# A change to a kernel

A Trainium2 kernel in Tile for eight cores. Each change is traced through the code before it is run; then its result is given, and at the end why.

## The inputs

From the reference program:

~~~python
kernel_name = 'mk_conv_seq_d2_conv_nchw64_06bdce'
~~~

The reference program's inputs, by name, type and shape, before any split over the cores:

~~~text
x: bfloat16 [16, 64, 64, 64]
L0_conv_wq: bfloat16 [64, 64, 1, 1]
L0_conv_q_gamma: bfloat16 [64]
L0_conv_q_beta: bfloat16 [64]
L0_conv_q_mean: bfloat16 [64]
L0_conv_q_var: bfloat16 [64]
L0_conv_wk: bfloat16 [64, 64, 3, 3]
L0_conv_k_gamma: bfloat16 [64]
L0_conv_k_beta: bfloat16 [64]
L0_conv_k_mean: bfloat16 [64]
L0_conv_k_var: bfloat16 [64]
L0_conv_wv: bfloat16 [64, 64, 1, 1]
L0_conv_v_gamma: bfloat16 [64]
L0_conv_v_beta: bfloat16 [64]
L0_conv_v_mean: bfloat16 [64]
L0_conv_v_var: bfloat16 [64]
L0_conv_pos_h: bfloat16 [64, 3, 1]
L0_conv_pos_w: bfloat16 [64, 1, 3]
L0_conv_o_gamma: bfloat16 [64]
L0_conv_o_beta: bfloat16 [64]
L0_conv_o_mean: bfloat16 [64]
L0_conv_o_var: bfloat16 [64]
L1_conv_Wg: bfloat16 [32, 64]
L1_conv_bg: bfloat16 [32]
L1_conv_Wt: bfloat16 [32, 64]
L1_conv_bt: bfloat16 [32]
L1_conv_Wp: bfloat16 [32, 64]
L1_conv_bp: bfloat16 [32]
L1_conv_Ww: bfloat16 [64, 32]
L1_conv_bw: bfloat16 [64]
~~~

## The kernel

This version passes the check below.

~~~python
import ml_dtypes
import numpy as np
import concourse.bass as bass
import concourse.tile as tile
from concourse import mybir
BF = mybir.dt.bfloat16
F32 = mybir.dt.float32
ACT = mybir.ActivationFunctionType
ALU = mybir.AluOpType
AX = mybir.AxisListType
SHIFT = 24.0
EPS = 1e-5
def input_shard_spec():
    return {"x": (("core_a", "core_b", "hbm"), None, None, None)}
TL = [0, 1, 2, 3, 5, 6, 7, 8]
POOL_PV = (2, 8)
def _consts():
    ident = np.eye(128, dtype=np.float32)
    p = np.arange(128)
    ih = np.arange(16)
    m16 = ((p[:, None] // 64 == ih[None, :] // 8) & ((p[:, None] % 64) // 8 == ih[None, :] % 8)).astype(np.float32)
    z = np.zeros((128, 136), np.float32)
    z[p, 7 + 8 * (p % 16)] = 1.0
    sab = np.zeros((128, 2, 32), np.float32)
    sab[:, 0, :16] = m16
    sab[:, 1, 16:] = m16
    dsel = np.zeros((128, 2), np.float32)
    dsel[32, 0] = 1.0
    dsel[96, 1] = 1.0
    return np.concatenate([ident, m16, z, sab.reshape(128, 64), dsel], axis=1)
def kernel(tc, ins, outs):
    nc = tc.nc
    out = outs[0]
    g = {k.replace("L0_conv_", "").replace("L1_conv_", ""): v for k, v in ins.items()}
    cst_np = _consts()
    NCST = cst_np.shape[1]
    cst_d = nc.inline_tensor(cst_np.astype(ml_dtypes.bfloat16), name="consts")
    with (
        tc.sbuf_pool(name="cst", bufs=1) as cp,
        tc.sbuf_pool(name="big", bufs=1) as bp,
        tc.sbuf_pool(name="work", bufs=2) as wp,
        tc.sbuf_pool(name="pp", bufs=6) as ppool,
        tc.tile_pool(name="dr", bufs=1, space=bass.MemoryType.DRAM) as dp,
        nc.allow_low_precision(reason="bf16 attention weights"),
    ):
        x_sb = bp.tile([128, 4096], BF, name="x_sb")
        xsrc = g["x"].rearrange("b c h w -> (b c) (h w)")
        cst = cp.tile([128, NCST], BF, name="cst")
        wk_n = cp.tile([64, 64, 9], BF, name="wk_n")
        wqv_n = cp.tile([64, 2, 64], BF, name="wqv_n")
        par = cp.tile([32, 128], BF, name="par")
        wl = cp.tile([96, 64], BF, name="wl")
        wwn = cp.tile([64, 128], BF, name="wwn")
        nc.vector.memset(par[:], 0.0)
        nc.vector.memset(wwn[:], 0.0)
        names = [n + s for n in "qkvo" for s in ("_var", "_gamma", "_beta", "_mean")]
        def pload(eng, r, src, rep, n):
            eng.dma_start(
                out=par[r : r + 1, :].rearrange("p (r c) -> p r c", r=rep)[:, :, 0:n],
                in_=src.unsqueeze(0).unsqueeze(0).broadcast_to([1, rep, n]),
            )
        nc.scalar.dma_start(out=cst[:], in_=cst_d[:, :])
        nc.sync.dma_start(out=wk_n[:], in_=g["wk"].rearrange("o i a b -> o i (a b)"))
        for r, nm in enumerate(names):
            pload(nc.gpsimd if r % 4 < 2 else nc.sync, r, g[nm][:], 2, 64)
        for k, nm in enumerate(("wq", "wv")):
            nc.scalar.dma_start(out=wqv_n[:, k, :], in_=g[nm].rearrange("o i a b -> o (i a b)"))
        for k in range(4):
            nc.sync.dma_start(out=x_sb[:, 1024 * k : 1024 * k + 1024], in_=xsrc[:, 1024 * k : 1024 * k + 1024])
        pload(nc.gpsimd, 16, g["bt"][:], 4, 32)
        pload(nc.gpsimd, 17, g["bw"][:], 2, 64)
        pload(nc.gpsimd, 24, g["bg"][:], 2, 32)
        for k, nm in enumerate(("pos_h", "pos_w")):
            srcT = g[nm].rearrange("c a b -> (a b) c")
            for r in range(2):
                nc.sync.dma_start(out=par[18 + 3 * k : 21 + 3 * k, 64 * r : 64 * r + 64], in_=srcT)
        for k, nm in enumerate(("Wt", "Wp", "Wg")):
            nc.sync.dma_start(out=wl[32 * k : 32 * k + 32, :], in_=g[nm][:, :])
        nc.sync.dma_start(out=wwn[:, 0:32], in_=g["Ww"][:, :])
        ident = cst[:, 0:128]
        m16 = cst[:, 128:144]
        zsel = cst[:, 144:280]
        sab = cst[:, 280:344].rearrange("p (a k) -> p a k", a=2)
        dsel = cst[:, 344:346]
        kE = bp.tile([128, 66, 66], BF, name="kE")
        vE = bp.tile([128, 66, 66], BF, name="vE")
        kO = bp.tile([128, 66, 64], BF, name="kO")
        vO = bp.tile([128, 66, 64], BF, name="vO")
        for t in (kE, vE):
            nc.vector.memset(t[:, 0, :], 0.0)
            nc.vector.memset(t[:, 65, :], 0.0)
            nc.vector.memset(t[:, 1:65, 0:1], 0.0)
            nc.vector.memset(t[:, 1:65, 65:66], 0.0)
        for t in (kO, vO):
            nc.vector.memset(t[:, 0, :], 0.0)
            nc.vector.memset(t[:, 65, :], 0.0)
        q = [bp.tile([128, 512], BF, name=f"q{c}") for c in range(8)]
        xm = [bp.tile([128, 512], BF, name=f"xm{c}") for c in range(8)]
        th = [bp.tile([128, 512], BF, name=f"th{c}") for c in range(8)]
        fi = [bp.tile([128, 512], BF, name=f"fi{c}") for c in range(8)]
        gt = [bp.tile([128, 4, 2, 64], BF, name=f"gt{c}") for c in range(8)]
        rdall = bp.tile([128, 8, 64], BF, name="rdall")
        for c in range(8):
            nc.gpsimd.memset(gt[c][:, :, :, 32:64], 0.0)
            nc.gpsimd.memset(gt[c][:, :, :, 32:33], 1.0)
        with (
            tc.psum_pool(name="l0", bufs=2) as l0p,
            tc.psum_pool(name="acc", bufs=2) as accp,
            tc.psum_pool(name="fp", bufs=2) as fpool,
        ):
            prm_ps = l0p.tile([128, 32], BF, tag="l0", name="prm_ps")
            nc.tensor.transpose(prm_ps[:], par[:], ident[:32, :32])
            prm = cp.tile([128, 32], F32, name="prm")
            nc.vector.tensor_copy(prm[:], prm_ps[:])
            pv4 = prm[:, 0:16].rearrange("p (n s) -> p n s", s=4)
            sd = cp.tile([128, 4], F32, name="sd")
            inv = cp.tile([128, 4], F32, name="inv")
            bia = cp.tile([128, 4], F32, name="bia")
            nc.vector.tensor_scalar(sd[:], pv4[:, :, 0], EPS, None, ALU.add)
            nc.scalar.activation(sd[:], sd[:], ACT.Sqrt)
            nc.vector.reciprocal(inv[:], sd[:])
            nc.vector.tensor_tensor(inv[:], inv[:], pv4[:, :, 1], ALU.mult)
            nc.vector.tensor_tensor(bia[:], inv[:], pv4[:, :, 3], ALU.mult)
            nc.vector.tensor_tensor(bia[:], pv4[:, :, 2], bia[:], ALU.subtract)
            nc.vector.tensor_tensor(inv[:, 2:3], inv[:, 2:3], inv[:, 3:4], ALU.mult)
            nc.vector.tensor_tensor(bia[:, 2:3], bia[:, 2:3], inv[:, 3:4], ALU.mult)
            wsc = cp.tile([64, 11, 2, 64], BF, name="wsc")
            wT = cp.tile([128, 11, 128], BF, name="wT")
            nc.gpsimd.memset(wT[:], 0.0)
            for r in range(2):
                nc.vector.tensor_scalar(wsc[:, 0:9, r, :], wk_n[:].rearrange("p c t -> p t c"), inv[0:64, 1:2], None, ALU.mult)
            nc.vector.tensor_scalar(wsc[:, 9], wqv_n[:, 0, :].unsqueeze(1).broadcast_to([64, 2, 64]), inv[0:64, 0:1], None, ALU.mult)
            nc.vector.tensor_scalar(wsc[:, 10], wqv_n[:, 1, :].unsqueeze(1).broadcast_to([64, 2, 64]), inv[0:64, 2:3], None, ALU.mult)
            for a, n in ((0, 6), (6, 5)):
                tp = l0p.tile([128, 8, 64], BF, tag="l0", name="tp")
                for k in range(n):
                    nc.tensor.transpose(tp[:, k, :], wsc[:, a + k].rearrange("p r c -> p (r c)"), ident[:64, :64])
                for i in range(2):
                    sl = slice(64 * i, 64 * i + 64)
                    nc.vector.tensor_copy(wT[sl, a : a + n, sl], tp[sl, :n, :])
            pos = cp.tile([128, 3, 3], F32, name="pos")
            posw = cp.tile([128, 9, 16], BF, name="posw")
            nc.vector.tensor_tensor(pos[:], prm[:, 18:21].unsqueeze(2).broadcast_to([128, 3, 3]), prm[:, 21:24].unsqueeze(1).broadcast_to([128, 3, 3]), ALU.add)
            nc.vector.tensor_tensor(posw[:], pos[:].rearrange("p a b -> p (a b)").unsqueeze(2).broadcast_to([128, 9, 16]), m16.unsqueeze(1).broadcast_to([128, 9, 16]), ALU.mult)
            posu = cp.tile([128, 8, 16], BF, name="posu")
            nc.vector.tensor_copy(posu[:, 0:4, :], posw[:, 0:4, :])
            nc.vector.tensor_copy(posu[:, 4:8, :], posw[:, 5:9, :])
            wld = cp.tile([96, 2, 64], BF, name="wld")
            wpr = cp.tile([128, 4, 128], BF, name="wpr")
            nc.gpsimd.memset(wpr[:], 0.0)
            nc.vector.tensor_copy(wld[:], wl[:].unsqueeze(1).broadcast_to([96, 2, 64]))
            nc.vector.tensor_copy(wwn[:, 64:96], wwn[:, 0:32])
            tp = l0p.tile([128, 8, 64], BF, tag="l0", name="tp")
            tpf = tp[:].rearrange("p a b -> p (a b)")
            nc.tensor.transpose(tpf[:, 0:96], wld[:].rearrange("p r c -> p (r c)"), ident[:96, :96])
            nc.tensor.transpose(tpf[:, 128:192], wwn[:], ident[:64, :64])
            for i in range(2):
                sl = slice(64 * i, 64 * i + 64)
                for k in range(2):
                    nc.vector.tensor_copy(
                        wpr[sl, k, sl].rearrange("p (r d) -> p r d", r=2), tpf[sl, 32 * k : 32 * k + 32].unsqueeze(1).broadcast_to([64, 2, 32])
                    )
                nc.vector.tensor_copy(wpr[sl, 2, 32 * i : 32 * i + 32], tpf[sl, 64:96])
                nc.vector.tensor_copy(wpr[sl, 3, sl], tpf[sl, 128:192])
            wtT, wpT, wgT, wwT = (wpr[:, k, :] for k in range(4))
            bgc = cp.tile([128, 1], BF, name="bgc")
            bwv = cp.tile([128, 1], F32, name="bwv")
            nc.vector.tensor_copy(bgc[:], prm[:, 24:25])
            bps = l0p.tile([128, 1], F32, tag="l0", name="bps")
            nc.tensor.matmul(bps[:], wwT, bgc[:], start=True, stop=True)
            nc.vector.tensor_tensor(bwv[:], bps[:], prm[:, 17:18], ALU.add)
            nsh = cp.tile([128, 1], F32, name="nsh")
            nc.vector.memset(nsh[:], -SHIFT)
            x3 = x_sb[:].rearrange("p (h w) -> p h w", w=64)
            def conv(c):
                r0 = 8 * c
                xs = x_sb[:, 512 * c : 512 * c + 512]
                kp = l0p.tile([128, 8, 64], F32, tag="l0", name="kp")
                order = [(1, 1)] + [(a, b) for a in range(3) for b in range(3) if (a, b) != (1, 1)]
                for n, (a, b) in enumerate(order):
                    lo, hi = r0 + a - 1, r0 + a + 7
                    o0 = max(0, -lo)
                    o1 = 8 - max(0, hi - 64)
                    c0, c1 = (1, 64) if b == 0 else ((0, 63) if b == 2 else (0, 64))
                    nc.tensor.matmul(
                        kp[:, o0:o1, c0:c1], wT[:, a * 3 + b, :], x3[:, lo + o0 : lo + o1, c0 + b - 1 : c1 + b - 1],
                        start=(n == 0), stop=(n == 8),
                    )
                nc.vector.tensor_scalar(kE[:, r0 + 1 : r0 + 9, 1:65], kp[:], bia[:, 1:2], 0.0, ALU.add, ALU.max)
                nc.gpsimd.tensor_copy(kO[:, r0 + 1 : r0 + 9, :], kE[:, r0 + 1 : r0 + 9, 1:65])
                qp = l0p.tile([128, 512], F32, tag="l0", name="qp")
                nc.tensor.matmul(qp[:], wT[:, 9, :], xs, start=True, stop=True)
                nc.vector.tensor_scalar(q[c][:], qp[:], bia[:, 0:1], 0.0, ALU.add, ALU.max)
                vp = l0p.tile([128, 8, 64], F32, tag="l0", name="vp")
                nc.tensor.matmul(vp[:], wT[:, 10, :], xs, start=True, stop=True)
                nc.scalar.activation(vE[:, r0 + 1 : r0 + 9, 1:65], vp[:], ACT.Identity, bias=bia[:, 2:3])
                nc.gpsimd.tensor_copy(vO[:, r0 + 1 : r0 + 9, :], vE[:, r0 + 1 : r0 + 9, 1:65])
            def win3(E, O, r0, dx, dy0=0, ndy=3):
                src = O if dx == 1 else E
                c0 = 0 if dx != 2 else 2
                v = src[:, r0 + dy0 : r0 + dy0 + 8, c0 : c0 + 64]
                rs = v.ap[1][0]
                return bass.AP(v.tensor, v.offset, [list(v.ap[0]), [rs, ndy], [rs, 8], [1, 64]])
            st = {}
            def logit(c):
                r0 = 8 * c
                qk = wp.tile([128, 9, 512], BF, name="qk")
                qk5 = qk[:].rearrange("p (a b) (h w) -> p a b h w", b=3, w=64)
                q3 = q[c][:].rearrange("p (h w) -> p h w", w=64).unsqueeze(1).broadcast_to([128, 3, 8, 64])
                for dx in range(3):
                    nc.vector.tensor_tensor(qk5[:, :, dx], win3(kE, kO, r0, dx), q3, ALU.mult)
                lg = l0p.tile([128, 512], F32, tag="l0", name="lg")
                for r in range(4):
                    nc.tensor.matmul(lg[32 * r : 32 * r + 32, :], posu[:, 2 * r : 2 * r + 2, :].rearrange("p a b -> p (a b)"), q[c][:], start=True, stop=False, skip_group_check=True, tile_position=(0, 32 * r))
                for b in range(2):
                    for r in range(4):
                        nc.tensor.matmul(lg[32 * r : 32 * r + 32, :], sab[:, b, :], qk[:, TL[2 * r + b], :], start=False, stop=(b == 1), skip_group_check=True, tile_position=(0, 32 * r))
                l4 = l0p.tile([16, 512], F32, tag="l0", name="l4")
                nc.tensor.matmul(l4[:], posw[:, 4, :], q[c][:], start=True, stop=False)
                nc.tensor.matmul(l4[:], m16, qk[:, 4, :], start=False, stop=True)
                P8 = wp.tile([128, 512], BF, name="P8")
                P1 = wp.tile([16, 512], BF, name="P1")
                nc.scalar.activation(P8[:], lg[:], ACT.Exp, bias=nsh[:])
                nc.scalar.activation(P1[:], l4[:], ACT.Exp, bias=nsh[:16, :])
                pd = dp.tile([10, 16, 512], BF, name=f"pd{c}")
                nc.sync.dma_start(out=pd[0:4].rearrange("t g n -> (t g) n"), in_=P8[0:64, :])
                nc.sync.dma_start(out=pd[5:9].rearrange("t g n -> (t g) n"), in_=P8[64:128, :])
                nc.sync.dma_start(out=pd[4], in_=P1[:])
                ab = wp.tile([128, 10, 512], BF, name="ab")
                den = l0p.tile([128, 64], F32, tag="l0", name="den")
                for s in range(8):
                    nc.tensor.matmul(den[:], zsel[:, 7 - s : 135 - s], P8[:, 64 * s : 64 * s + 64], start=(s == 0), stop=False)
                for s in range(8):
                    nc.tensor.matmul(den[:], zsel[0:16, 7 - s : 135 - s], P1[:, 64 * s : 64 * s + 64], start=False, stop=(s == 7))
                nc.vector.reciprocal(rdall[:, c, :], den[:])
                nc.sync.dma_start(out=pd[9].rearrange("g (s n) -> (g s) n", s=8), in_=rdall[:, c, :])
                abf = ab[:].rearrange("(g c) t n -> c g t n", c=8)
                for k in range(8):
                    nc.sync.dma_start(out=abf[k], in_=pd[:].rearrange("t g n -> g t n"))
                st[c] = (ab, ab[:, 9, :])
            def pvs(c):
                r0 = 8 * c
                ab, rb = st[c]
                ab5 = ab[:, 0:9, :].rearrange("p (a b) (h w) -> p a b h w", b=3, w=64)
                for t in POOL_PV:
                    dy, dx = divmod(t, 3)
                    nc.gpsimd.tensor_tensor(ab5[:, dy : dy + 1, dx], win3(vE, vO, r0, dx, dy, 1), ab5[:, dy : dy + 1, dx], ALU.mult)
                for dx in range(3):
                    dys = [dy for dy in range(3) if dy * 3 + dx not in POOL_PV]
                    d0, nd = dys[0], len(dys)
                    nc.vector.tensor_tensor(ab5[:, d0 : d0 + nd, dx], win3(vE, vO, r0, dx, d0, nd), ab5[:, d0 : d0 + nd, dx], ALU.mult)
                sm = l0p.tile([128, 512], F32, tag="l0", name="sm")
                ts_ = [t for t in (0, 3, 6, 1, 4, 7, 2, 5, 8) if t not in POOL_PV] + list(POOL_PV)
                for n, t in enumerate(ts_):
                    nc.tensor.matmul(sm[:], ident, ab[:, t, :], start=(n == 0), stop=(n == 8))
                xr = wp.tile([128, 512], F32, name="xr")
                nc.vector.tensor_tensor(xr[:], sm[:], rb, ALU.mult)
                nc.vector.tensor_scalar(xm[c][:], xr[:], bia[:, 3:4], 0.0, ALU.add, ALU.max)
            def proj(c):
                tps = l0p.tile([128, 512], F32, tag="l0", name="tps")
                nc.tensor.matmul(tps[:], wtT, xm[c][:], start=True, stop=True)
                nc.vector.tensor_scalar(th[c][:], tps[:], prm[:, 16:17], None, ALU.add)
                fps = l0p.tile([128, 512], F32, tag="l0", name="fps")
                nc.tensor.matmul(fps[:], wpT, xm[c][:], start=True, stop=True)
                nc.vector.tensor_copy(fi[c][:], fps[:])
                gp = l0p.tile([128, 4, 2, 32], F32, tag="l0", name="gp")
                for m in range(4):
                    nc.tensor.matmul(gp[:, m].rearrange("p a b -> p (a b)"), xm[c][:, 128 * m : 128 * m + 128], wgT[:, 0:64], start=True, stop=True)
                nc.vector.tensor_copy(gt[c][:, :, :, 0:32], gp[:])
            acc = {}
            pend = []
            def av(s):
                j, c, pr, Ps, first, last = s
                for k in range(2):
                    for i in range(2):
                        m = 2 * pr + k
                        nc.tensor.matmul(
                            acc[j][64 * i : 64 * i + 64, :], gt[c][:, m, i, :], Ps[i][:, k, :],
                            start=(first and m == 0), stop=(last and m == 3), skip_group_check=True,
                        )
            def step(j, c, pr, first, last):
                if first and pr == 0:
                    acc[j] = accp.tile([128, 512], F32, tag="acc", name="acc")
                Ps = []
                for i in range(2):
                    ft = fpool.tile([128, 2, 512], F32, tag="f", name="ft")
                    for k in range(2):
                        m = 2 * pr + k
                        rg = slice(32 * (2 * i + k), 32 * (2 * i + k) + 32)
                        nc.tensor.matmul(ft[:, k, :], fi[c][rg, 128 * m : 128 * m + 128], th[j][rg, :], start=True, stop=True)
                    pt = ppool.tile([128, 2, 512], BF, tag="p", name="pt")
                    nc.scalar.activation(pt[:], ft[:], ACT.Exp)
                    Ps.append(pt)
                pend.append((j, c, pr, Ps, first, last))
                if len(pend) > 1:
                    av(pend.pop(0))
            def flush():
                while pend:
                    av(pend.pop(0))
            def epi(j):
                Y = wp.tile([128, 512], BF, name="Y")
                nc.vector.tensor_copy(Y[:], acc[j][:])
                dps = l0p.tile([128, 4, 2], F32, tag="l0", name="dps")
                wps = l0p.tile([128, 4, 128], F32, tag="l0", name="wps")
                for m in range(4):
                    nc.tensor.matmul(dps[:, m, :], Y[:, 128 * m : 128 * m + 128], dsel, start=True, stop=True)
                    nc.tensor.matmul(wps[:, m, :], Y[:, 128 * m : 128 * m + 128], wwT, start=True, stop=True)
                rec = wp.tile([128, 4, 2], F32, name="rec")
                nc.vector.reciprocal(rec[:], dps[:])
                yT = wp.tile([128, 4, 2, 64], BF, name="yT")
                nc.vector.tensor_tensor(yT[:], wps[:].rearrange("p m (i o) -> p m i o", i=2), rec[:].unsqueeze(3).broadcast_to([128, 4, 2, 64]), ALU.mult)
                fin = l0p.tile([128, 512], F32, tag="l0", name="fin")
                nc.tensor.matmul(fin[:], ident, xm[j][:], start=True, stop=False)
                for m in range(4):
                    nc.tensor.matmul(fin[:, 128 * m : 128 * m + 128], yT[:, m].rearrange("p i o -> p (i o)"), ident, start=False, stop=(m == 3))
                yo = wp.tile([128, 512], BF, name="yo")
                nc.vector.tensor_scalar(yo[:], fin[:], bwv[:, 0:1], None, ALU.add)
                every = wp.tile([128, 8, 512], BF, name="every")
                with tc.collective(replica_groups=[list(range(8))], shared_outs=[every[:]], sems=1) as cc:
                    (recv,) = cc.sems
                    cc.remote_dma_broadcast_einops(every[:], yo[:], remote_sem=recv, repeat="R p f -> S p R f")
                    cc.wait_inc(recv, 16, acquire=[every[:]])
                nc.sync.dma_start(
                    out=out.rearrange("(r i) c h w -> (i c) r (h w)", i=2)[:, :, 512 * j : 512 * j + 512], in_=every[:]
                )
            for n in range(-3, 10):
                if 0 <= n < 8:
                    pvs(n)
                    proj(n)
                if 0 <= n + 1 < 8:
                    logit(n + 1)
                if 0 <= n + 3 < 8:
                    conv(n + 3)
                c = n - 1
                if 0 <= c < 8:
                    js = [0, 1] if c != 1 else [1, 0, 1]
                    for pr in range(2):
                        step(0, c, pr, c == 0, c == 7)
                    if c == 1:
                        for pr in range(2):
                            step(1, 0, pr, True, False)
                    if c >= 1:
                        for pr in range(2):
                            step(1, c, pr, False, c == 7)
            flush()
            epi(0)
            for j in range(2, 8):
                for c in range(8):
                    for pr in range(2):
                        step(j, c, pr, c == 0, c == 7)
                    if c == 1:
                        epi(j - 1)
            flush()
            epi(7)
~~~

## The check

Each version is built for the chip and then run in the instruction-level simulator with its race detector on. The run must end, and the outputs must be finite and agree with the reference within bounds. A version can fail by a data race, a semaphore race, a deadlock, NaN or inf, wrong values, a read of memory that it has not written, or a refusal by the build. The simulator fills memory that was never written with NaN and refuses most reads of bytes that still belong to an earlier tile. Tile gives a tile its slot at its first write; tiles of one tag take their slots in the order in which the code first writes them, while other ready work may be reordered; a deadlock over slots is found when the kernel is built.

## Change 1, to the kernel above

~~~diff
--- before.py
+++ after.py
@@ -103,12 +103,14 @@
         for c in range(8):
             nc.gpsimd.memset(gt[c][:, :, :, 32:64], 0.0)
             nc.gpsimd.memset(gt[c][:, :, :, 32:33], 1.0)
-        with (
-            tc.psum_pool(name="l0", bufs=2) as l0p,
-            tc.psum_pool(name="acc", bufs=2) as accp,
-            tc.psum_pool(name="fp", bufs=2) as fpool,
-        ):
-            prm_ps = l0p.tile([128, 32], BF, tag="l0", name="prm_ps")
+        with tc.psum_pool(name="ps", bufs=1) as psp:
+            cnt = {"l0": 0, "f1": 0, "f2": 0, "acc": 0}
+            def bank(b, shape, dtype, name):
+                return psp.tile(shape, dtype, name=name, tag=f"{name}_{b}", offset=2048 * b)
+            def l0t(shape, dtype, name):
+                cnt["l0"] += 1
+                return bank(cnt["l0"] % 2, shape, dtype, name)
+            prm_ps = l0t([128, 32], BF, "prm_ps")
             nc.tensor.transpose(prm_ps[:], par[:], ident[:32, :32])
             prm = cp.tile([128, 32], F32, name="prm")
             nc.vector.tensor_copy(prm[:], prm_ps[:])
@@ -132,7 +134,7 @@
             nc.vector.tensor_scalar(wsc[:, 9], wqv_n[:, 0, :].unsqueeze(1).broadcast_to([64, 2, 64]), inv[0:64, 0:1], None, ALU.mult)
             nc.vector.tensor_scalar(wsc[:, 10], wqv_n[:, 1, :].unsqueeze(1).broadcast_to([64, 2, 64]), inv[0:64, 2:3], None, ALU.mult)
             for a, n in ((0, 6), (6, 5)):
-                tp = l0p.tile([128, 8, 64], BF, tag="l0", name="tp")
+                tp = l0t([128, 8, 64], BF, "tp")
                 for k in range(n):
                     nc.tensor.transpose(tp[:, k, :], wsc[:, a + k].rearrange("p r c -> p (r c)"), ident[:64, :64])
                 for i in range(2):
@@ -150,7 +152,7 @@
             nc.gpsimd.memset(wpr[:], 0.0)
             nc.vector.tensor_copy(wld[:], wl[:].unsqueeze(1).broadcast_to([96, 2, 64]))
             nc.vector.tensor_copy(wwn[:, 64:96], wwn[:, 0:32])
-            tp = l0p.tile([128, 8, 64], BF, tag="l0", name="tp")
+            tp = l0t([128, 8, 64], BF, "tp")
             tpf = tp[:].rearrange("p a b -> p (a b)")
             nc.tensor.transpose(tpf[:, 0:96], wld[:].rearrange("p r c -> p (r c)"), ident[:96, :96])
             nc.tensor.transpose(tpf[:, 128:192], wwn[:], ident[:64, :64])
@@ -166,18 +168,19 @@
             bgc = cp.tile([128, 1], BF, name="bgc")
             bwv = cp.tile([128, 1], F32, name="bwv")
             nc.vector.tensor_copy(bgc[:], prm[:, 24:25])
-            bps = l0p.tile([128, 1], F32, tag="l0", name="bps")
+            bps = l0t([128, 1], F32, "bps")
             nc.tensor.matmul(bps[:], wwT, bgc[:], start=True, stop=True)
             nc.vector.tensor_tensor(bwv[:], bps[:], prm[:, 17:18], ALU.add)
             nsh = cp.tile([128, 1], F32, name="nsh")
             nc.vector.memset(nsh[:], -SHIFT)
             x3 = x_sb[:].rearrange("p (h w) -> p h w", w=64)
-            def conv(c):
-                r0 = 8 * c
-                xs = x_sb[:, 512 * c : 512 * c + 512]
-                kp = l0p.tile([128, 8, 64], F32, tag="l0", name="kp")
+            def convk(c, part):
+                r0 = 8 * c
+                if part == 0:
+                    st["kp"] = l0t([128, 8, 64], F32, "kp")
+                kp = st["kp"]
                 order = [(1, 1)] + [(a, b) for a in range(3) for b in range(3) if (a, b) != (1, 1)]
-                for n, (a, b) in enumerate(order):
+                for n, (a, b) in list(enumerate(order))[5 * part : 5 + 4 * part]:
                     lo, hi = r0 + a - 1, r0 + a + 7
                     o0 = max(0, -lo)
                     o1 = 8 - max(0, hi - 64)
@@ -186,14 +189,28 @@
                         kp[:, o0:o1, c0:c1], wT[:, a * 3 + b, :], x3[:, lo + o0 : lo + o1, c0 + b - 1 : c1 + b - 1],
                         start=(n == 0), stop=(n == 8),
                     )
-                nc.vector.tensor_scalar(kE[:, r0 + 1 : r0 + 9, 1:65], kp[:], bia[:, 1:2], 0.0, ALU.add, ALU.max)
+            def evac_relu(o, i, b, act):
+                if act:
+                    nc.scalar.activation(o, i, ACT.Relu, bias=b)
+                else:
+                    nc.vector.tensor_scalar(o, i, b, 0.0, ALU.add, ALU.max)
+            def convk_ev(c, act):
+                r0 = 8 * c
+                evac_relu(kE[:, r0 + 1 : r0 + 9, 1:65], st["kp"][:], bia[:, 1:2], act)
                 nc.gpsimd.tensor_copy(kO[:, r0 + 1 : r0 + 9, :], kE[:, r0 + 1 : r0 + 9, 1:65])
-                qp = l0p.tile([128, 512], F32, tag="l0", name="qp")
-                nc.tensor.matmul(qp[:], wT[:, 9, :], xs, start=True, stop=True)
-                nc.vector.tensor_scalar(q[c][:], qp[:], bia[:, 0:1], 0.0, ALU.add, ALU.max)
-                vp = l0p.tile([128, 8, 64], F32, tag="l0", name="vp")
-                nc.tensor.matmul(vp[:], wT[:, 10, :], xs, start=True, stop=True)
-                nc.scalar.activation(vE[:, r0 + 1 : r0 + 9, 1:65], vp[:], ACT.Identity, bias=bia[:, 2:3])
+            def convq(c, act):
+                qp = l0t([128, 512], F32, "qp")
+                nc.tensor.matmul(qp[:], wT[:, 9, :], x_sb[:, 512 * c : 512 * c + 512], start=True, stop=True)
+                evac_relu(q[c][:], qp[:], bia[:, 0:1], act)
+            def convv(c, act):
+                r0 = 8 * c
+                vp = l0t([128, 8, 64], F32, "vp")
+                nc.tensor.matmul(vp[:], wT[:, 10, :], x_sb[:, 512 * c : 512 * c + 512], start=True, stop=True)
+                vd = vE[:, r0 + 1 : r0 + 9, 1:65]
+                if act:
+                    nc.scalar.activation(vd, vp[:], ACT.Identity, bias=bia[:, 2:3])
+                else:
+                    nc.vector.tensor_scalar(vd, vp[:], bia[:, 2:3], None, ALU.add)
                 nc.gpsimd.tensor_copy(vO[:, r0 + 1 : r0 + 9, :], vE[:, r0 + 1 : r0 + 9, 1:65])
             def win3(E, O, r0, dx, dy0=0, ndy=3):
                 src = O if dx == 1 else E
@@ -202,22 +219,27 @@
                 rs = v.ap[1][0]
                 return bass.AP(v.tensor, v.offset, [list(v.ap[0]), [rs, ndy], [rs, 8], [1, 64]])
             st = {}
-            def logit(c):
-                r0 = 8 * c
-                qk = wp.tile([128, 9, 512], BF, name="qk")
-                qk5 = qk[:].rearrange("p (a b) (h w) -> p a b h w", b=3, w=64)
+            def qkp(c, dx):
+                r0 = 8 * c
+                if dx == 0:
+                    st["qk", c] = wp.tile([128, 9, 512], BF, name="qk")
+                qk5 = st["qk", c][:].rearrange("p (a b) (h w) -> p a b h w", b=3, w=64)
                 q3 = q[c][:].rearrange("p (h w) -> p h w", w=64).unsqueeze(1).broadcast_to([128, 3, 8, 64])
-                for dx in range(3):
-                    nc.vector.tensor_tensor(qk5[:, :, dx], win3(kE, kO, r0, dx), q3, ALU.mult)
-                lg = l0p.tile([128, 512], F32, tag="l0", name="lg")
+                nc.vector.tensor_tensor(qk5[:, :, dx], win3(kE, kO, r0, dx), q3, ALU.mult)
+            def logits(c):
+                qk = st["qk", c]
+                lg = l0t([128, 512], F32, "lg")
                 for r in range(4):
                     nc.tensor.matmul(lg[32 * r : 32 * r + 32, :], posu[:, 2 * r : 2 * r + 2, :].rearrange("p a b -> p (a b)"), q[c][:], start=True, stop=False, skip_group_check=True, tile_position=(0, 32 * r))
                 for b in range(2):
                     for r in range(4):
                         nc.tensor.matmul(lg[32 * r : 32 * r + 32, :], sab[:, b, :], qk[:, TL[2 * r + b], :], start=False, stop=(b == 1), skip_group_check=True, tile_position=(0, 32 * r))
-                l4 = l0p.tile([16, 512], F32, tag="l0", name="l4")
+                l4 = l0t([16, 512], F32, "l4")
                 nc.tensor.matmul(l4[:], posw[:, 4, :], q[c][:], start=True, stop=False)
                 nc.tensor.matmul(l4[:], m16, qk[:, 4, :], start=False, stop=True)
+                st["lg", c] = lg, l4
+            def lexp(c):
+                lg, l4 = st["lg", c]
                 P8 = wp.tile([128, 512], BF, name="P8")
                 P1 = wp.tile([16, 512], BF, name="P1")
                 nc.scalar.activation(P8[:], lg[:], ACT.Exp, bias=nsh[:])
@@ -226,129 +248,215 @@
                 nc.sync.dma_start(out=pd[0:4].rearrange("t g n -> (t g) n"), in_=P8[0:64, :])
                 nc.sync.dma_start(out=pd[5:9].rearrange("t g n -> (t g) n"), in_=P8[64:128, :])
                 nc.sync.dma_start(out=pd[4], in_=P1[:])
-                ab = wp.tile([128, 10, 512], BF, name="ab")
-                den = l0p.tile([128, 64], F32, tag="l0", name="den")
+                st["P", c] = P8, P1, pd
+            def dens(c):
+                P8, P1, pd = st["P", c]
+                den = l0t([128, 64], F32, "den")
                 for s in range(8):
                     nc.tensor.matmul(den[:], zsel[:, 7 - s : 135 - s], P8[:, 64 * s : 64 * s + 64], start=(s == 0), stop=False)
                 for s in range(8):
                     nc.tensor.matmul(den[:], zsel[0:16, 7 - s : 135 - s], P1[:, 64 * s : 64 * s + 64], start=False, stop=(s == 7))
-                nc.vector.reciprocal(rdall[:, c, :], den[:])
+                st["den", c] = den
+            def recips(c):
+                P8, P1, pd = st["P", c]
+                nc.vector.reciprocal(rdall[:, c, :], st["den", c][:])
                 nc.sync.dma_start(out=pd[9].rearrange("g (s n) -> (g s) n", s=8), in_=rdall[:, c, :])
+                ab = wp.tile([128, 10, 512], BF, name="ab")
                 abf = ab[:].rearrange("(g c) t n -> c g t n", c=8)
                 for k in range(8):
                     nc.sync.dma_start(out=abf[k], in_=pd[:].rearrange("t g n -> g t n"))
-                st[c] = (ab, ab[:, 9, :])
-            def pvs(c):
-                r0 = 8 * c
-                ab, rb = st[c]
-                ab5 = ab[:, 0:9, :].rearrange("p (a b) (h w) -> p a b h w", b=3, w=64)
+                st["ab", c] = ab
+            def pvp(c):
+                r0 = 8 * c
+                ab5 = st["ab", c][:, 0:9, :].rearrange("p (a b) (h w) -> p a b h w", b=3, w=64)
                 for t in POOL_PV:
                     dy, dx = divmod(t, 3)
                     nc.gpsimd.tensor_tensor(ab5[:, dy : dy + 1, dx], win3(vE, vO, r0, dx, dy, 1), ab5[:, dy : dy + 1, dx], ALU.mult)
-                for dx in range(3):
-                    dys = [dy for dy in range(3) if dy * 3 + dx not in POOL_PV]
-                    d0, nd = dys[0], len(dys)
-                    nc.vector.tensor_tensor(ab5[:, d0 : d0 + nd, dx], win3(vE, vO, r0, dx, d0, nd), ab5[:, d0 : d0 + nd, dx], ALU.mult)
-                sm = l0p.tile([128, 512], F32, tag="l0", name="sm")
-                ts_ = [t for t in (0, 3, 6, 1, 4, 7, 2, 5, 8) if t not in POOL_PV] + list(POOL_PV)
-                for n, t in enumerate(ts_):
-                    nc.tensor.matmul(sm[:], ident, ab[:, t, :], start=(n == 0), stop=(n == 8))
+            def pvd(c, dx):
+                r0 = 8 * c
+                ab5 = st["ab", c][:, 0:9, :].rearrange("p (a b) (h w) -> p a b h w", b=3, w=64)
+                dys = [dy for dy in range(3) if dy * 3 + dx not in POOL_PV]
+                d0, nd = dys[0], len(dys)
+                nc.vector.tensor_tensor(ab5[:, d0 : d0 + nd, dx], win3(vE, vO, r0, dx, d0, nd), ab5[:, d0 : d0 + nd, dx], ALU.mult)
+            sord = [t for t in (0, 3, 6, 1, 4, 7, 2, 5, 8) if t not in POOL_PV] + list(POOL_PV)
+            def sig(c, part):
+                if part == 0:
+                    st["sm"] = l0t([128, 512], F32, "sm")
+                for n, t in list(enumerate(sord))[5 * part : 5 + 4 * part]:
+                    nc.tensor.matmul(st["sm"][:], ident, st["ab", c][:, t, :], start=(n == 0), stop=(n == 8))
+            def xout(c):
                 xr = wp.tile([128, 512], F32, name="xr")
-                nc.vector.tensor_tensor(xr[:], sm[:], rb, ALU.mult)
+                nc.vector.tensor_tensor(xr[:], st["sm"][:], st["ab", c][:, 9, :], ALU.mult)
                 nc.vector.tensor_scalar(xm[c][:], xr[:], bia[:, 3:4], 0.0, ALU.add, ALU.max)
-            def proj(c):
-                tps = l0p.tile([128, 512], F32, tag="l0", name="tps")
+            def pth(c):
+                tps = l0t([128, 512], F32, "tps")
                 nc.tensor.matmul(tps[:], wtT, xm[c][:], start=True, stop=True)
                 nc.vector.tensor_scalar(th[c][:], tps[:], prm[:, 16:17], None, ALU.add)
-                fps = l0p.tile([128, 512], F32, tag="l0", name="fps")
+            def pfi(c):
+                fps = l0t([128, 512], F32, "fps")
                 nc.tensor.matmul(fps[:], wpT, xm[c][:], start=True, stop=True)
                 nc.vector.tensor_copy(fi[c][:], fps[:])
-                gp = l0p.tile([128, 4, 2, 32], F32, tag="l0", name="gp")
+            def pgt(c):
+                gp = l0t([128, 4, 2, 32], F32, "gp")
                 for m in range(4):
                     nc.tensor.matmul(gp[:, m].rearrange("p a b -> p (a b)"), xm[c][:, 128 * m : 128 * m + 128], wgT[:, 0:64], start=True, stop=True)
                 nc.vector.tensor_copy(gt[c][:, :, :, 0:32], gp[:])
             acc = {}
             pend = []
-            def av(s):
-                j, c, pr, Ps, first, last = s
-                for k in range(2):
+            def qk_exp(j, c, ms, i, ft, pt):
+                for k, m in enumerate(ms):
+                    rg = slice(32 * (2 * i + m % 2), 32 * (2 * i + m % 2) + 32)
+                    nc.tensor.matmul(ft[:, 512 * k : 512 * k + 512], fi[c][rg, 128 * m : 128 * m + 128], th[j][rg, :], start=True, stop=True)
+                nc.scalar.activation(pt, ft[:], ACT.Exp)
+            def av(u):
+                j, c, ms, Ps = u
+                for k, m in enumerate(ms):
                     for i in range(2):
-                        m = 2 * pr + k
                         nc.tensor.matmul(
-                            acc[j][64 * i : 64 * i + 64, :], gt[c][:, m, i, :], Ps[i][:, k, :],
-                            start=(first and m == 0), stop=(last and m == 3), skip_group_check=True,
+                            acc[j][64 * i : 64 * i + 64, :], gt[c][:, m, i, :], Ps[i][:, 512 * k : 512 * k + 512],
+                            start=(c == 0 and m == 0), stop=(c == 7 and m == 3), skip_group_check=True,
                         )
-            def step(j, c, pr, first, last):
-                if first and pr == 0:
-                    acc[j] = accp.tile([128, 512], F32, tag="acc", name="acc")
+            def unit(j, c, ms):
+                n = len(ms)
+                if j not in acc:
+                    if j < 3:
+                        acc[j] = bank(2 + j, [128, 512], F32, "acc")
+                    else:
+                        acc[j] = bank(2 + (j + 1) % 2, [128, 512], F32, "acc")
                 Ps = []
                 for i in range(2):
-                    ft = fpool.tile([128, 2, 512], F32, tag="f", name="ft")
-                    for k in range(2):
-                        m = 2 * pr + k
-                        rg = slice(32 * (2 * i + k), 32 * (2 * i + k) + 32)
-                        nc.tensor.matmul(ft[:, k, :], fi[c][rg, 128 * m : 128 * m + 128], th[j][rg, :], start=True, stop=True)
-                    pt = ppool.tile([128, 2, 512], BF, tag="p", name="pt")
-                    nc.scalar.activation(pt[:], ft[:], ACT.Exp)
+                    if n == 1:
+                        cnt["f1"] += 1
+                        ft = bank(5 + cnt["f1"] % 3, [128, 512], F32, "ft")
+                    else:
+                        cnt["f2"] += 1
+                        ft = bank(4 + 2 * (cnt["f2"] % 2), [128, 1024], F32, "fw")
+                    pt = ppool.tile([128, 512 * n], BF, tag=f"p{n}", name=f"pt{n}")
+                    qk_exp(j, c, ms, i, ft, pt[:])
                     Ps.append(pt)
-                pend.append((j, c, pr, Ps, first, last))
+                pend.append((j, c, ms, Ps))
                 if len(pend) > 1:
                     av(pend.pop(0))
             def flush():
                 while pend:
                     av(pend.pop(0))
-            def epi(j):
-                Y = wp.tile([128, 512], BF, name="Y")
-                nc.vector.tensor_copy(Y[:], acc[j][:])
-                dps = l0p.tile([128, 4, 2], F32, tag="l0", name="dps")
-                wps = l0p.tile([128, 4, 128], F32, tag="l0", name="wps")
-                for m in range(4):
-                    nc.tensor.matmul(dps[:, m, :], Y[:, 128 * m : 128 * m + 128], dsel, start=True, stop=True)
-                    nc.tensor.matmul(wps[:, m, :], Y[:, 128 * m : 128 * m + 128], wwT, start=True, stop=True)
-                rec = wp.tile([128, 4, 2], F32, name="rec")
-                nc.vector.reciprocal(rec[:], dps[:])
-                yT = wp.tile([128, 4, 2, 64], BF, name="yT")
-                nc.vector.tensor_tensor(yT[:], wps[:].rearrange("p m (i o) -> p m i o", i=2), rec[:].unsqueeze(3).broadcast_to([128, 4, 2, 64]), ALU.mult)
-                fin = l0p.tile([128, 512], F32, tag="l0", name="fin")
-                nc.tensor.matmul(fin[:], ident, xm[j][:], start=True, stop=False)
-                for m in range(4):
-                    nc.tensor.matmul(fin[:, 128 * m : 128 * m + 128], yT[:, m].rearrange("p i o -> p (i o)"), ident, start=False, stop=(m == 3))
-                yo = wp.tile([128, 512], BF, name="yo")
-                nc.vector.tensor_scalar(yo[:], fin[:], bwv[:, 0:1], None, ALU.add)
-                every = wp.tile([128, 8, 512], BF, name="every")
-                with tc.collective(replica_groups=[list(range(8))], shared_outs=[every[:]], sems=1) as cc:
-                    (recv,) = cc.sems
-                    cc.remote_dma_broadcast_einops(every[:], yo[:], remote_sem=recv, repeat="R p f -> S p R f")
-                    cc.wait_inc(recv, 16, acquire=[every[:]])
-                nc.sync.dma_start(
-                    out=out.rearrange("(r i) c h w -> (i c) r (h w)", i=2)[:, :, 512 * j : 512 * j + 512], in_=every[:]
-                )
-            for n in range(-3, 10):
-                if 0 <= n < 8:
-                    pvs(n)
-                    proj(n)
-                if 0 <= n + 1 < 8:
-                    logit(n + 1)
-                if 0 <= n + 3 < 8:
-                    conv(n + 3)
-                c = n - 1
-                if 0 <= c < 8:
-                    js = [0, 1] if c != 1 else [1, 0, 1]
-                    for pr in range(2):
-                        step(0, c, pr, c == 0, c == 7)
-                    if c == 1:
+            def epi_pieces(j):
+                s_ = {}
+                def e1():
+                    s_["Y"] = bp.tile([128, 512], BF, name=f"Y{j}")
+                    nc.vector.tensor_copy(s_["Y"][:], acc[j][:])
+                def e2():
+                    Y = s_["Y"]
+                    s_["d"] = dps = l0t([128, 4, 2], F32, "dps")
+                    s_["w"] = wps = l0t([128, 4, 128], F32, "wps")
+                    for m in range(4):
+                        nc.tensor.matmul(dps[:, m, :], Y[:, 128 * m : 128 * m + 128], dsel, start=True, stop=True)
+                        nc.tensor.matmul(wps[:, m, :], Y[:, 128 * m : 128 * m + 128], wwT, start=True, stop=True)
+                    rec = wp.tile([128, 4, 2], F32, name="rec")
+                    nc.vector.reciprocal(rec[:], dps[:])
+                    s_["yT"] = yT = wp.tile([128, 4, 2, 64], BF, name="yT")
+                    nc.vector.tensor_tensor(yT[:], wps[:].rearrange("p m (i o) -> p m i o", i=2), rec[:].unsqueeze(3).broadcast_to([128, 4, 2, 64]), ALU.mult)
+                def e3():
+                    yT = s_["yT"]
+                    fin = l0t([128, 512], F32, "fin")
+                    nc.tensor.matmul(fin[:], ident, xm[j][:], start=True, stop=False)
+                    for m in range(4):
+                        nc.tensor.matmul(fin[:, 128 * m : 128 * m + 128], yT[:, m].rearrange("p i o -> p (i o)"), ident, start=False, stop=(m == 3))
+                    yo = wp.tile([128, 512], BF, name="yo")
+                    nc.vector.tensor_scalar(yo[:], fin[:], bwv[:, 0:1], None, ALU.add)
+                    every = wp.tile([128, 8, 512], BF, name="every")
+                    with tc.collective(replica_groups=[list(range(8))], shared_outs=[every[:]], sems=1) as cc:
+                        (recv,) = cc.sems
+                        cc.remote_dma_broadcast_einops(every[:], yo[:], remote_sem=recv, repeat="R p f -> S p R f")
+                        cc.wait_inc(recv, 16, acquire=[every[:]])
+                    nc.sync.dma_start(
+                        out=out.rearrange("(r i) c h w -> (i c) r (h w)", i=2)[:, :, 512 * j : 512 * j + 512], in_=every[:]
+                    )
+                return [e1, e2, e3]
+            E = mybir.EngineType
+            with tc.manual_schedule(engines={E.PE, E.Activation, E.DVE}):
+                queue = []
+                def u():
+                    if queue:
+                        j, c, m = queue.pop(0)
+                        unit(j, c, [m])
+                for n in range(-2, 9):
+                    cv, lo, pv, pj = n + 2, n + 1, n, n - 1
+                    hc, hl, hp, hj = (0 <= z < 8 for z in (cv, lo, pv, pj))
+                    early = n < 1
+                    u()
+                    if hc:
+                        convk(cv, 0)
+                    if hj:
+                        xout(pj)
+                    u()
+                    if hc:
+                        convk(cv, 1)
+                    u()
+                    if hc:
+                        convk_ev(cv, early)
+                    if hj:
+                        pth(pj)
+                    u()
+                    if hj:
+                        pfi(pj)
+                    u()
+                    if hj:
+                        pgt(pj)
+                    if hl:
+                        qkp(lo, 0)
+                    if hj:
+                        js = range(min(pj, 2) + 1)
+                        for j in js:
+                            for c in ([pj] if j < pj or pj > 2 else range(pj + 1)):
+                                queue += [(j, c, m) for m in range(4)]
+                    u()
+                    if hc:
+                        convq(cv, early)
+                    if hl:
+                        qkp(lo, 1)
+                    u()
+                    if hc:
+                        convv(cv, early)
+                    if hl:
+                        qkp(lo, 2)
+                    u()
+                    if hl:
+                        logits(lo)
+                    u()
+                    if hl:
+                        lexp(lo)
+                    if hp:
+                        pvp(pv)
+                        pvd(pv, 0)
+                    u()
+                    if hl:
+                        dens(lo)
+                    if hp:
+                        pvd(pv, 1)
+                    if hl:
+                        recips(lo)
+                    u()
+                    if hp:
+                        pvd(pv, 2)
+                        sig(pv, 0)
+                    u()
+                    if hp:
+                        sig(pv, 1)
+                while queue:
+                    u()
+                flush()
+                eps = [epi_pieces(j) for j in range(3)]
+                for e in (eps[2], eps[0], eps[1]):
+                    e.pop(0)()
+                todo = eps[0] + eps[1] + eps[2]
+                for j in range(3, 8):
+                    for c in range(8):
                         for pr in range(2):
-                            step(1, 0, pr, True, False)
-                    if c >= 1:
-                        for pr in range(2):
-                            step(1, c, pr, False, c == 7)
-            flush()
-            epi(0)
-            for j in range(2, 8):
-                for c in range(8):
-                    for pr in range(2):
-                        step(j, c, pr, c == 0, c == 7)
-                    if c == 1:
-                        epi(j - 1)
-            flush()
-            epi(7)
+                            unit(j, c, [2 * pr, 2 * pr + 1])
+                            if todo:
+                                todo.pop(0)()
+                    todo += epi_pieces(j)
+                flush()
+                while todo:
+                    todo.pop(0)()
~~~

### Trace

1. The diff in order.
 - Three PSUM pools (`l0`, `acc`, `fp`) become one pool `ps`. `bank(b, ...)` gives each tile a fixed offset `2048 * b` and tag `{name}_{b}`, and `l0t` alternates banks 1, 0, 1, ...
 - Preparation tiles `prm_ps`, `tp`, `bps` move to `l0t`.
 - `conv` splits into `convk` (two parts), `convk_ev`, `convq`, `convv`, with ScalarE evacuation when `early`.
 - `logit` splits into `qkp`, `logits`, `lexp`, `dens`, `recips`. `pvs` splits into `pvp`, `pvd`, `sig`, `xout`. `proj` splits into `pth`, `pfi`, `pgt`. State passes through `st`.
 - `step` becomes `unit` with one or two `m`. `acc` takes banks 2, 3, 4; `ft` takes 5 to 7; `fw` takes pairs 4-5 and 6-7.
 - `epi` becomes three pieces, and `Y` moves to `bp` as eight tiles.
 - The main loop runs under `manual_schedule` for PE, Activation and DVE.

2. Part slices. `[5 * part : 5 + 4 * part]` gives 0:5 for part 0 and 5:9 for part 1. `start=(n == 0)` and `stop=(n == 8)` use the enumerated index, so `kp` and `sm` each receive nine matmuls, started once. `sord` is 0,3,6,1,4,7,5,2,8, which is all nine taps. Closed.

3. Can two live `l0` tiles meet in one bank, which would block an in-order PE? A full trip allocates kp, tps, fps, gp, qp, vp, lg, l4, den, sm, ten in all.
 - Tiles live together: `lg` with `l4`, and `sm` with the next trip's `kp`. Both pairs are consecutive allocations, hence in different banks.
 - `kp` spans units, but units take no `l0` tile. `convk_ev` reads it before `pth` and `pfi`.
 - `den` follows `lexp`, which has read `lg`. `recips` reads `den` before `sig(pv, 0)`.
 - `sm` is read by `xout(pj)` after `convk(cv, 0)` and before `pth` takes the second bank.
 First trip n=-2: kp, qp, vp, each read before the tile two later. Trip n=7: tps, fps, gp, sm. Trip n=8: `xout(7)`, then tps, fps, gp. The argument needs only that neighbours alternate, so odd trip counts do not matter. No cycle.

4. Preparation tiles are outside the manual block: `prm_ps_1`, `tp_0`, `tp_1`, `tp_0`, `bps_1`. Could the third `tp` be overtaken by `kp_0` and starve? By its data `kp` needs only the first two `tp`. But `kp`'s release hangs on `convk_ev`, which needs `bia`, not `wpr`. The first user of `wpr` in the manual order is `pth(0)` at n=1, after earlier holders of bank 0 have been read. No cycle.

5. Units and producers. `queue` is filled after `pgt(pj)`, so `fi`, `th` and `gt` of the listed chunks are written.
 - pj=0: (0,0). pj=1: (0,1),(1,0),(1,1). pj=2: (0,2),(1,2),(2,0),(2,1),(2,2). pj=3 to 7: j=0,1,2 with c=pj.
 Each j sees c=0..7 once and in order. `start=(c == 0 and m == 0)` therefore falls on the first `av` of each accumulator and `stop` on the last.

6. Phase-one banks. `acc` holds 2, 3, 4 and `ft` rotates 6, 7, 5. A reused `ft` bank waits on an Exp three tiles earlier in program order. `pend` keeps one unit, so at most four `pt1` tiles are needed of six.

7. Row tiles. The Trainium skill's PSUM page says different row tiles must not write one bank at the same time. Each `ft` gets one matmul, in its own bank. `fw` puts `k=0` and `k=1` in separate banks through `ft[:, 512 * k : 512 * k + 512]`. Rows `32 * (2 * i + m % 2)` equal the old `2 * i + k`, and both copies are in `fi` and `th`. Two accumulators written by full-row matmuls stay on disjoint partitions. Closed.

8. Phase change. The first `fw` has f2=1: banks 6-7; the next: banks 4-5. Bank 4 held `acc[2]`. After `flush()`, `for e in (eps[2], eps[0], eps[1])` runs each `e1`, so `acc[2]`, `acc[0]` and `acc[1]` are all copied to their own `Y` tiles before the first wide unit. `acc[3]` goes to bank 2, `acc[4]` to 3, `acc[5]` to 2.
 Is `acc[3]` copied after its last `av`? The first `unit(4, ...)` pops that `av`, and only then `todo.pop(0)()` runs `e1(3)`. `todo` had six entries against sixteen units, so it was empty. `acc[5]` is first written a whole j later. The final pieces run after `flush()`. Closed.

9. Halo reads. `qkp(lo, ·)` needs k rows of chunks lo-1 to lo+1. `cv = lo + 1`, and `convk_ev(cv, early)` precedes `qkp(lo, 0)`. `q[lo]` came a trip earlier. `pvp`/`pvd` for pv=n need v of n+1, written at trip n-1. At lo=7 row 65 is the zeroed border.

10. `st` and work slots. `st["sm"]` and `st["kp"]` are overwritten only after their readers. `ab[c]` is taken at n=c-1 and last read by `xout` at n=c+1; `ab[c+2]` is taken later in that same trip, so two slots suffice. `qk`, `P8`, `P1`, `rec`, `yT` and `yo` have shorter lives. `pd[9]` is written before the eight reads of `pd`.

11. Operands. `ACT.Relu` with a [128,1] bias computes max(kp+b, 0), and ScalarE may read PSUM. VectorE's `ALU.add` for `vd` equals Identity plus bias. GpSimd's compute touches only SBUF.

12. Space. Bytes per partition: `bp` is 92,688 with the eight `Y`; `wp` is about 67,700; `pp` is 6·1024 + 6·2048 = 18,432; `cst` about 10,500. That is roughly 185 KiB against the 208 KiB usable. PSUM uses exactly eight banks.

13. Collective under the manual order. `yo` may wait on the send two epilogues back, and that on peers whose code is the same. The `e3` pieces come in the same order on every core: 0, 1, 2, 3, ... No cycle of cores appears. `every` rotates through two slots with the same acquire and output DMA. The builder's handling of a collective in this block is not printed.

14. Weighing. No fault was found. The riskiest access is the `fw` write into bank 4 over `acc[2]`; it is closed by `for e in (eps[2], eps[0], eps[1])` before the wide units. The residual doubt is that differently tagged tiles at one offset rely on the builder to order them. The forecast is a pass.

Verdict before the run: it passes the check (chance of passing: 80 in 100).

### Result

The version passed the check.

## Why change 1 passed

A near version deadlocked:

~~~text
concourse.bass_interp.DeadlockException: Deadlock detected!
Tile fw_2109 (needed by I-2111, InstMatmult from kernel.py::309) is waiting for a slot of tag 'fw_4' of pool 'ps' (bufs=1); live tiles on the bytes of that tag's free slots: acc_1048.
If tiles on the same bytes must be live at the same time, give one of them other bytes, for example with offset= or a larger ring window.
Core 0, ins I-2112, InstMatmult from kernel.py::309 deadlocked waiting for instruction I-2111, InstMatmult from kernel.py::309 to start in instruction I-2112
[cut]
~~~

From that version to this one:

~~~diff
--- before.py
+++ after.py
@@ -344,5 +344,5 @@
                 s_ = {}
                 def e1():
-                    s_["Y"] = wp.tile([128, 512], BF, name="Y")
+                    s_["Y"] = bp.tile([128, 512], BF, name=f"Y{j}")
                     nc.vector.tensor_copy(s_["Y"][:], acc[j][:])
                 def e2():
@@ -447,5 +447,8 @@
                     u()
                 flush()
-                todo = epi_pieces(0) + epi_pieces(1) + epi_pieces(2)
+                eps = [epi_pieces(j) for j in range(3)]
+                for e in (eps[2], eps[0], eps[1]):
+                    e.pop(0)()
+                todo = eps[0] + eps[1] + eps[2]
                 for j in range(3, 8):
                     for c in range(8):
~~~

The riskiest point is the change of PSUM layout after `flush()`. The wide tile `bank(4 + 2 * (cnt["f2"] % 2), [128, 1024], F32, "fw")` covers banks 4-5 or 6-7, and bank 4 holds `acc[2]`, placed by `bank(2 + j, ...)`. Under `manual_schedule` PE, Activation and DVE keep the written order. So the copy that frees bank 4 must not stand in that order behind work that itself waits for the unit that takes `fw_4`; writing it before that unit is the plain way. Here `for e in (eps[2], eps[0], eps[1])` runs the three `e1` copies first.

The near version put them in `todo = epi_pieces(0) + epi_pieces(1) + epi_pieces(2)`, popped one entry after each unit. The first wide `unit` takes both `fw_6` and `fw_4` before any pop, and the `e1` of j=2 stands seventh. The message fits: `fw_2109` waits for a slot of `fw_4`, and the live tile on those bytes is `acc_1048`, by the code `acc[2]`. Its reader, the `e1` copy of j=2, stood on DVE behind the `reciprocal` of the `e2` of j=0, whose matmuls stand on PE behind the waiting one. The rule, from the message, is that live tiles of different tags on the same bytes exclude each other.

With three copies made up front, three `Y` live together. `Y{j}` in the `bufs=1` pool `bp` gives each its own bytes, where two slots of `wp` hold only two, so the third copy would have had to wait for the last read of an earlier `Y` (not run).

On a chip. No chip run of this version is shown, and a pass in the simulator leaves that open.

The trace in hindsight. Step 8 decided it: it found the bank 4 overlap and the line that copies `acc[2]` before the first wide unit.

Step 5's list of units holds when recounted. Step 8's "six entries against sixteen units" holds too: three lists of two pieces, and eight c by two pr.

Step 12's 92,688 for `bp` holds as well: 8,192 for `x_sb`, 2·8,712 + 2·8,448 for the k and v tiles, 32·1,024 for `q`, `xm`, `th` and `fi`, 8·1,024 for `gt`, 1,024 for `rdall` and 8·1,024 for `Y`.

The result settles step 14's doubt about tags sharing an offset, and step 13's unprinted builder handling of the collective, for the checker.

To carry over. When fixed PSUM offsets let a later tile cover an earlier accumulator under a manual schedule, check that the accumulator's last reader does not stand behind work that waits for the first later tile on its bytes, and that the copies then live together each have a slot.
